# A change to a kernel

A Trainium2 kernel in raw Bass. Each change is traced through the code before it is run; then its result is given, and at the end why.

## The inputs

From the reference program:

~~~python
kernel_name = 'mk_perceiver_d2_seqx_r8_8d0760'
~~~

The reference program's inputs, by name, type and shape:

~~~text
x: float32 [32, 64, 256]
ctx_512: float32 [32, 1601, 64]
L0_xattn_Wq: float32 [256, 256]
L0_xattn_Wkv_expand: float32 [512, 64]
L0_xattn_Wout: float32 [256, 256]
L0_attn_Wq: float32 [256, 256]
L0_attn_bq: float32 [256]
L0_attn_Wk: float32 [256, 256]
L0_attn_bk: float32 [256]
L0_attn_Wv: float32 [256, 256]
L0_attn_bv: float32 [256]
L0_attn_Wo: float32 [256, 256]
L0_attn_bo: float32 [256]
L0_ffn_w1: float32 [1024, 256]
L0_ffn_w2: float32 [256, 1024]
L1_xattn_Wq: float32 [2048, 256]
L1_xattn_w_kc_q: float32 [16, 128, 192]
L1_xattn_w_kc_kv: float32 [16, 128, 64]
L1_xattn_W_qr: float32 [16, 192, 64]
L1_xattn_W_kr: float32 [16, 64, 64]
L1_xattn_Wo: float32 [256, 2048]
L1_attn_Wq: float32 [256, 256]
L1_attn_Wk: float32 [256, 256]
L1_attn_Wv: float32 [256, 256]
L1_attn_Wo: float32 [256, 256]
L1_ffn_gate_w: float32 [16, 256]
L1_ffn_sgate_w: float32 [1, 256]
L1_ffn_w13: float32 [16, 352, 256]
L1_ffn_w2: float32 [16, 256, 176]
L1_ffn_shared_gate_up_w: float32 [1408, 256]
L1_ffn_shared_down_w: float32 [256, 704]
~~~

## The kernel

This version passes the check below. Parts that the changes do not touch are left out, as marked.

~~~python
import math
from contextlib import ExitStack
from itertools import product
import numpy as np
import concourse.bass as bass
from concourse import mybir
F32 = mybir.dt.float32
F32R = mybir.dt.float32r
BF16 = mybir.dt.bfloat16
ALU = mybir.AluOpType
ACT = mybir.ActivationFunctionType
AX = mybir.AxisListType
P = 128
B, S, D = 32, 64, 256
NT = B * S // P
DC = D // P
H, DH = 16, 16
NP = H // 2
SLOTS = 2
# ... lines 20 to 22 left out
DCX = 64
FF = 1024
ROUND = 1.5 * 2.0 ** 23
LOWEST = -(2.0 - 2.0 ** -7) * 2.0 ** 127
LEAD = 2
class Steps:
    def __init__(self, engine, sem):
        self.engine, self.sem, self.base, self.n = engine, sem, 0, 0
# ... lines 31 to 40 left out
def rounds(engine, first, order, start=lambda r: None):
# ... lines 42 to 54 left out
def staggered(engine, first, body, start=lambda r: None):
    def at(r, g, ahead):
        return r + (g + ahead) // SLOTS, (g + ahead) % SLOTS
    for stage, tile in first:
        stage(*at(0, 0, tile))
    peel = -(-max(ahead for _, ahead in body) // SLOTS)
    with engine.Fori(0, ROUNDS - peel) as r:
        start(r)
        for g in range(SLOTS):
            for stage, ahead in body:
                stage(*at(r, g, ahead))
    start(ROUNDS - peel)
    for r in range(ROUNDS - peel, ROUNDS):
        for g in range(SLOTS):
# ... lines 69 to 75 stand in the diff
    stats = [sb(f"{name}_stats{g}", [P, 6]) for g in G]
    mv = [sb(f"{name}_mv{g}", [P, 3]) for g in G]
    rstd = [sb(f"{name}_rstd{g}", [P, 1]) for g in G]
    xn = [sb(f"{name}_xn{g}", [P, D]) for g in G]
    xnT = [sb(f"{name}_xnT{g}", [P, DC, P]) for g in G]
    qT = [sb(f"{name}_qT{g}", [P, DC, P]) for g in G]
    kbd = [sb(f"{name}_kbd{g}", [P, DC, 4, P]) for g in G]
    vbd = [sb(f"{name}_vbd{g}", [P, 2, NP, 2 * DH]) for g in G]
    prob = [sb(f"{name}_prob{g}", [P, H, S]) for g in G]
# ... lines 85 to 88 left out
    front = [pb(f"{name}_front{g}", [P, 512]) for g in G]
# ... lines 90 to 93 left out
    if kind == "bias":
        added = sb(f"{name}_added", [P, D])
        bk4 = sb(f"{name}_bk4", [P, DC, 4])
# ... lines 97 to 106 left out
    s_qk = sem("attention_qk_made")
# ... lines 108 to 119 left out
    s_y = sem("attention_out_made")
    s_x = sem("attention_x_updated")
    s_zero = sem("attention_zeros_set")
    s_bo = sem("attention_bias_made")
# ... lines 124 to 129 stand in the diff
    def is_first(r):
        return isinstance(r, int) and r == 0
    def upto(r, g):
        return r * SLOTS + before + g + 1
# ... lines 134 to 145 stand in the diff
                        pool.wait_ge(s_qk, two_before(r, g))
                        pool.wait_ge(s_v, two_before(r, g))
                        pool.tensor_copy(ctxT[g][:, :], w["ctx"][:, bass.ds((r * SLOTS + g) * P, P)])\
                            .then_inc(s_ctx, 1)
                    pool.wait_ge(s_var, upto(r, g))
                    pool.tensor_tensor(rstd[g][:, :], mv[g][:, 1:2], const["minus_half"][:, 0:1], ALU.pow)\
                        .then_inc(s_rstd, 1)
# ... lines 153 to 158 stand in the diff
            if nth == 0:
                pe.sem_inc(s_qk, LEAD)
                pe.sem_inc(s_v, LEAD)
            def turn_x(r, g):
# ... lines 163 to 168 stand in the diff
            def bank_free(r, g):
                if not (isinstance(r, int) and r * SLOTS + g < 3):
                    pe.wait_ge(s_x, two_before(r, g) - 1)
            def project_qk(r, g):
                if kind != "rope":
                    bank_free(r, g)
                pe.wait_ge(s_xTc, upto(r, g))
# ... lines 176 to 184 left out
                else:
                    pe.wait_ge(s_ctx, upto(r, g))
# ... lines 187 to 193 left out
                last.then_inc(s_qk, 1)
# ... lines 195 to 208 left out
            def turn_qk(r, g):
                bank_free(r, g)
                pe.wait_ge(s_qkc, r * SLOTS + g + 1)
                for c in range(2 * DC):
                    last = pe.transpose(front[g][:, c * P:(c + 1) * P], qk[g][:, c * P:(c + 1) * P], ident[:, :])
# ... lines 214 to 219 stand in the diff
                for c in range(DC):
                    for u in range(2):
                        rows = slice(S * u, S * u + S)
# ... lines 223 to 227 left out
            def turn_probs(r, g):
                pe.wait_ge(s_exp, upto(r, g))
# ... lines 230 to 233 left out
            def values(r, g):
                pe.wait_ge(s_pTc, upto(r, g))
# ... lines 236 to 246 left out
            def out(r, g):
                last_tile = isinstance(r, int) and r * SLOTS + g == NT - 1
                pe.wait_ge(s_on, upto(r, g))
                pe.wait_ge(s_vc, upto(r, g) if last_tile else upto(r, g) + 1)
                for c in range(DC):
# ... lines 252 to 258 stand in the diff
                                     start=(c == 0), stop=(c == DC - 1))
                last.then_inc(s_bo, 1)
                pe.wait_ge(s_boc, 1)
            if kind == "rope":
                staggered(pe, ((turn_x, 0), (turn_x, 1), (project_qk, 0), (project_qk, 1), (turn_qk, 0), (turn_qk, 1),
# ... lines 264 to 273 left out
        def _(act):
            def keep_xT(r, g):
                act.wait_ge(s_xT, upto(r, g))
                act.copy(xnT[g][:, :, :], front[g][:, 0:D]).then_inc(s_xTc, 1)
            def keep_v(r, g):
                act.wait_ge(s_v, LEAD + upto(r, g))
                if is_first(r):
                    act.wait_ge(s_zero, SLOTS * (nth + 1))
# ... lines 282 to 284 left out
            def keep_qk(r, g):
                if kind == "rope":
                    act.wait_ge(s_qkT, r * SLOTS + g + 1)
                else:
                    act.wait_ge(s_qk, LEAD + upto(r, g))
                if kind == "bias":
                    if is_first(r) and g == 0:
                        act.wait_ge(s_boc, 1)
# ... lines 293 to 302 stand in the diff
                    for i in range(4):
                        last = act.activation(kbd[g][:, :, i, :], kT, ACT.Identity, scale=head4[:, i:i + 1])
                last.then_inc(s_kbd, 1)
            def exps(r, g):
                act.wait_ge(s_shift, upto(r, g))
                act.activation(prob[g][:, :, :], prob[g][:, :, :], ACT.Exp, scale=DH ** -0.5).then_inc(s_exp, 1)
            def keep_probT(r, g):
# ... lines 310 to 315 stand in the diff
                          ((keep_probT, 0), (keep_xT, 3), (exps, 1), (keep_qk, 2), (keep_v, 2)))
            else:
                staggered(act, ((keep_xT, 0), (keep_xT, 1), (keep_qk, 0), (keep_v, 0), (keep_qk, 1), (keep_v, 1),
                                (exps, 0)),
                          ((keep_probT, 0), (keep_xT, 2), (exps, 1), (keep_qk, 2), (keep_v, 2)))
        @block.vector
        def _(dve):
# ... lines 323 to 334 stand in the diff
                step.done(dve.bn_aggr(mv[g][:, 0:2], stats[g][:, :]))
                dve.tensor_scalar(mv[g][:, 1:2], mv[g][:, 1:2], EPS, None, ALU.add).then_inc(s_var, 1)
            def normalise(r, g):
                x = x_all[:, bass.ds(r * SLOTS + g, 1), :]
                dve.wait_ge(s_rstd, upto(r, g))
                if not is_first(r):
                    dve.wait_ge(s_xT, upto(r - 1, g))
# ... lines 342 to 347 stand in the diff
                sn = w["sin"][:, :].rearrange("p (n e) -> p n e", e=2)
                dve.tensor_tensor(t1[g][:, :], front[g][:, :], w["cos"][:, :], ALU.mult)
                dve.tensor_tensor(t2p[:, :, 0], fp[:, :, 1], sn[:, :, 0], ALU.mult)
                step.done(dve.tensor_tensor(t2p[:, :, 1], fp[:, :, 0], sn[:, :, 1], ALU.mult))
                dve.tensor_tensor(qk[g][:, :], t1[g][:, :], t2[g][:, :], ALU.add).then_inc(s_qkc, 1)
            def shift(r, g):
                dve.wait_ge(s_sc, upto(r, g))
# ... lines 355 to 358 left out
            def scale_heads(r, g):
                dve.wait_ge(s_o, upto(r, g))
                step.done(dve.reciprocal(rden[g][:, :], score[g][:, 0, D:2 * D]))
                dve.tensor_tensor(headsT[g][:, :, :], score[g][:, 0, 0:D].rearrange("p (c t) -> p c t", c=DC),
                                  rden[g][:, :].rearrange("p (c t) -> p c t", c=DC), ALU.mult).then_inc(s_on, 1)
            def update_x(r, g):
                dve.wait_ge(s_y, upto(r, g))
                if kind == "bias":
                    dve.wait_ge(s_xb, r * SLOTS + g + 1)
                x = x_all[:, bass.ds(r * SLOTS + g, 1), :].rearrange("p a (b d) -> p (a b) d", b=2)
                dve.tensor_tensor(x, vps[1 - g][:, :, P:D], x, ALU.add).then_inc(s_x, 1)
            def start(r):
                step.start(r * SLOTS * tile_steps + steps_before + steps_ahead)
            step.start(steps_before)
            if kind == "rope":
# ... lines 374 to 379 stand in the diff
                                (shift, 0), (gather, 3)),
                          ((shift, 1), (normalise, 3), (scale_heads, 0), (gather, 4), (update_x, 0)),
                          start)
    return steps_before + NT * tile_steps
CH, CK, CQ = 16, 128, 192
HALF = CQ // 2
CP = CH // 2
QW = CP * S
SKP = 1608
KQ = SKP // 4
NKT = -(-SK // P)
# ... lines 391 to 394 left out
def context_weights(sb, prep_sb, sem, a):
    kept = (sb("cx_wbig", [P, DC, CP, 2 * CQ]), sb("cx_mw", [P, CP, 2, 3, DCX]), sb("cx_wvo", [P, CP, D]))
    tables = (sb("cx_tab", [P, 2, 3, S]), sb("cx_kcos", [P, NKT, DCX]), sb("cx_ksin", [P, NKT, DCX]))
# ... lines 398 to 400 left out
    arrived = {kind: (sem(f"cx_{kind}_loaded"), 32) for kind in ("big", "rotated", "values")}
    arrived["tables"] = (sem("cx_tables_loaded"), 48)
    raw = {key: prep_sb(f"cx_{key}", shape) for key, shape in shapes.items()}
    pairs = [(raw[key][tuple(slice(None) for _ in shape)], a[f"cx_{key}"], arrived[kinds[key]][0])
# ... lines 405 to 409 left out
def absorbing_jobs(raw, wbig, mw, wvo):
    wq, wkcq, wqrT, wkrT, wkckv, woT = (raw[key] for key in ("wq", "wkcq", "wqrT", "wkrT", "wkckv", "woT"))
    def big(pe, o, n):
        j, c = divmod(n, DC)
        for e in range(2):
            last = pe.matmul(o[:, e * CQ:(e + 1) * CQ], wq[:, 2 * j + e, c * P:(c + 1) * P],
                             wkcq[:, 2 * j + e, :], start=True, stop=True)
        return last
    def rotated(pe, o, j):
        wide = [(0, 0, slice(0, P), slice(0, P)), (1, 2, slice(0, P), slice(0, P))]
        narrow = [(0, 1, slice(0, 64), slice(P, CQ)), (1, 1, slice(64, P), slice(P, CQ))]
        for pieces in (wide, narrow) if j % 2 == 0 else (narrow, wide):
            for cs, (e, tile, rows, cols) in product(range(2), pieces):
                at = (cs * 3 + tile) * DCX
                last = pe.matmul(o[rows, at:at + DCX], wqrT[:, 2 * j + e, cs, cols], wkrT[:, 2 * j + e, :],
                                 start=True, stop=True)
        return last
    def values(pe, o, j):
        for e in range(2):
            last = pe.matmul(o[DCX * e:DCX * e + DCX, 0:D], wkckv[:, 2 * j + e, :], woT[:, 2 * j + e, :],
                             start=True, stop=True)
        return last
    jobs = [(big, n, wbig[:, n % DC, n // DC, :], 2 * CQ, "big") for n in range(CP * DC)]
# ... lines 433 to 439 stand in the diff
    kr = sb("cx_kr", [P, NKT, DCX])
    khl = sb("cx_khl", [P, NKT, 2, DCX])
    kp = [sb(f"cx_kp{i}", [P, SKT], F32R) for i in range(2)]
# ... lines 443 to 450 left out
    rstd = sb("cx_rstd", [P, 1])
    xn = sb("cx_xn", [P, D])
    xnT = sb("cx_xnT", [P, DC, P])
# ... lines 454 to 460 stand in the diff
    mhalf = sb("cx_mhalf", [P, PIECES // 2, 2])
    nmax = sb("cx_nmax", [P, PIECES // 2])
    nmh = sb("cx_nmh", [P, PIECES // 2], BF16)
# ... lines 464 to 507 left out
    s_x = sem("cx_x_updated")
# ... lines 509 to 541 left out
    def is_first(n):
        return isinstance(n, int) and n == 0
    with nc.Block() as block:
        @block.sync
        def _(sp):
            def fetch(n):
                sp.dma_start(ctx[:, :, :], a["cx_ctxN"][bass.ds(n, 1), :, :, :]).then_inc(s_ctx, 16)
                sp.dma_start(ctxr[:, :, :], a["cx_ctxrN"][bass.ds(n, 1), :, :, :]).then_inc(s_ctx, 16)
            def move(n, e):
                sp.wait_ge(s_kp, KROUNDS * (n + 1))
                if not isinstance(n, int) or n >= 2:
                    sp.wait_ge(s_st, (n - 1) * 2 * NKT)
                sp.dma_start(k1[e][:, :].bitcast(F32), kp[e][:, 0:SKP].bitcast(F32)).then_inc(s_kd[e], 16)
                sp.dma_start(k2[e][0:DCX, :].bitcast(F32), kp[e][0:DCX, 0:SKP].bitcast(F32)).then_inc(s_kd[e], 16)
            def before():
                fetch(0)
                sp.wait_ge(s_kr, 1)
                fetch(1)
                sp.wait_ge(s_set, 6)
                move(0, 0)
                sp.wait_ge(s_kr, 2)
                fetch(2)
            def batch(n, t, e, more, next, far):
                if next:
                    move(n + 1, 1 - e)
                if far:
                    sp.wait_ge(s_kr, n + 3)
                    fetch(n + 3)
            batches(sp, before, batch)
        @block.gpsimd
        def _(pool):
            def rotate(n, part):
# ... lines 574 to 576 left out
                else:
                    pool.tensor_tensor(ctxr[:, :, :], ctxr[:, :, :], ksin[:, :, :], ALU.mult).then_inc(s_rope, 1)
            def sum_keys(n):
# ... lines 580 to 582 left out
                pool.tensor_tensor(kr[:, :, :], ctx[:, :, :], ctxr[:, :, :], ALU.add).then_inc(s_kr, 1)
# ... lines 584 to 586 left out
            def root(t):
                pool.wait_ge(s_var, t + 1)
                pool.tensor_tensor(rstd[:, :], mv[:, 1:2], const["minus_half"][:, 0:1], ALU.pow).then_inc(s_rstd, 1)
            def add(n, kt):
# ... lines 591 to 597 left out
                pool.tensor_tensor(acc[rows, :, :], sofar, prob[slot(kt)][rows, :, :], ALU.add).then_inc(s_acc, 1)
# ... lines 599 to 632 left out
        def _(pe):
# ... lines 634 to 756 left out
            def batch(n, t, e, more, next, far):
                for kt in range(NKT):
# ... lines 759 to 784 left out
                    if 0 <= kt - TURN_AT < KROUNDS and more:
                        if kt == TURN_AT and not is_first(n):
                            if e == 0:
                                pe.wait_ge(s_x, t)
# ... lines 789 to 795 left out
        def _(act):
# ... lines 797 to 830 left out
            def exps(n, kt):
                rows = slice(0, nk(kt))
                for p in range(2):
# ... lines 834 to 843 left out
                    act.activation(prob[slot(kt)][rows, p, :], st[p][rows, :], ACT.Exp).then_inc(s_exp, 1)
# ... lines 845 to 893 left out
        def _(dve):
            step = Steps(dve, s_dve)
            def gather(t, base):
# ... lines 897 to 901 left out
                dve.tensor_scalar(mv[:, 1:2], mv[:, 1:2], EPS, None, ALU.add).then_inc(s_var, 1)
            def normalise(t):
# ... lines 904 to 907 left out
                dve.tensor_scalar(xn[:, :], x, mv[:, 0:1], rstd[:, 0:1], ALU.subtract, ALU.mult).then_inc(s_xn, 1)
# ... lines 909 to 944 left out
            def scale_heads(n, e):
                dve.wait_ge(s_rcp, 2 * n + 2)
                dve.wait_ge(s_avk, n + 1)
                dve.tensor_tensor(heads[:, :, e, :], summed[:, :, :], misc[:, :].rearrange("p (j s) -> p j s", s=S),
                                  ALU.mult).then_inc(s_hd, 1)
            def update_x(t):
                dve.wait_ge(s_out, t + 1)
                x = x_all[:, bass.ds(t, 1), :]
                dve.tensor_tensor(x, misc[:, 0:D].unsqueeze(1), x, ALU.add).then_inc(s_x, 1)
            def before():
# ... lines 955 to 957 left out
                dve.tensor_copy(identb[:, :], ident[:, :]).then_inc(s_one, 1)
# ... lines 959 to 1001 left out
def context_layout(inp, a, rows, spread):
# ... lines 1003 to 1018 left out
    tab = np.stack([cos.T, sin.T], axis=0)
# ... lines 1020 to 1022 left out
    sin = sin * np.where(np.arange(DCX) < DCX // 2, -1.0, 1.0).astype(f)
    at = np.minimum(np.arange(SKT), SK - 1)
    def tiles(m):
        return np.moveaxis(m[..., at, :].reshape(m.shape[:-2] + (NKT, P, DCX)), -2, -3)
# ... lines 1027 to 1033 stand in the diff
    w1T = sb("f0_w1T", [P, DC, FF], BF16)
    w2T = sb("f0_w2T", [P, FC, D], BF16)
    s1row = sb("f0_s1row", [P, FF])
    s2row = sb("f0_s2row", [P, D])
    bias = sb("f0_round", [P, 2])
    with ExitStack() as prep:
        def psb(nm, shape, dt=F32):
# ... lines 1041 to 1048 stand in the diff
        q2 = psb("f0_q2", [P, DC, FF], BF16)
        diag = psb("f0_diag", [P, FC + DC, P])
        ones = psb("f0_ones", [P, P])
        w1ps = ppb("f0_w1ps", [P, DC, FF], BF16)
# ... lines 1053 to 1059 stand in the diff
        s_clip = sem("f0_w_clipped")
        s_q = sem("f0_w_quantised")
        s_diag = sem("f0_w_diagonals")
        s_ps = sem("f0_w_turned")
        s_rows = sem("f0_scale_rows")
        s_kept = sem("f0_w_kept")
        order = ((w2, q2, FC, DC, FF), (w1, q1, 0, FC, D))
# ... lines 1067 to 1074 stand in the diff
            def _(dve):
                step = Steps(dve, s_step)
                dve.memset(ones[:, :], 1.0)
                dve.memset(bias[:, 0:1], ROUND)
                dve.memset(bias[:, 1:2], -ROUND)
                for m, (w, q, lo, n, width) in enumerate(order):
                    sc, rc = asum[:, lo:lo + n], rec[:, lo:lo + n]
                    dve.wait_ge(s_load[m], 16)
                    step.done(dve.tensor_reduce(sc, w[:, :, :], AX.X, ALU.add, apply_absolute_value=True))
                    step.done(dve.tensor_scalar(sc, sc, 1.0 / width, 1e-5, ALU.mult, ALU.max))
                    dve.reciprocal(rc, sc).then_inc(s_scale, 1)
                for m, (w, q, lo, n, width) in enumerate(order):
                    for i in range(n):
                        last = dve.tensor_scalar(diag[:, lo + i, :], ident[:, :], asum[:, lo + i:lo + i + 1], None,
                                                 ALU.mult)
                    last.then_inc(s_diag, 1)
                    dve.wait_ge(s_scaled, m + 1)
                    dve.tensor_scalar(w[:, :, :], w[:, :, :], ROUND + 1.0, ROUND - 1.0, ALU.min, ALU.max)\
                        .then_inc(s_clip, 1)
                dve.wait_ge(s_ps, 1)
                dve.tensor_copy(w2T[:, :, :], w2ps[:, :, :])
                dve.wait_ge(s_rows, 1)
                dve.tensor_copy(s2row[:, :], s2ps[:, :])
                dve.wait_ge(s_ps, 2)
                dve.tensor_copy(w1T[:, 0, :], w1ps[:, 0, :]).then_inc(s_kept, 1)
            @block.scalar
            def _(act):
                for m, (w, q, lo, n, width) in enumerate(order):
                    act.wait_ge(s_scale, m + 1)
                    for i in range(n):
                        last = act.activation(w[:, i, :], w[:, i, :], ACT.Identity, bias=bias[:, 0:1],
                                              scale=rec[:, lo + i:lo + i + 1])
                    last.then_inc(s_scaled, 1)
                    act.wait_ge(s_clip, m + 1)
                    act.activation(q[:, :, :], w[:, :, :], ACT.Identity, bias=bias[:, 1:2]).then_inc(s_q, 1)
                act.wait_ge(s_rows, 2)
                act.copy(s1row[:, :], s1ps[:, :])
                act.wait_ge(s_ps, 2)
                act.copy(w1T[:, 1, :], w1ps[:, 1, :]).then_inc(s_kept, 1)
            @block.tensor
            def _(pe):
                pe.wait_ge(s_diag, 1)
                for i in range(DC):
                    last = pe.matmul(s2ps[:, i * P:(i + 1) * P], ones[:, :], diag[:, FC + i, :], start=True, stop=True)
                last.then_inc(s_rows, 1)
                pe.wait_ge(s_q, 1)
                for i in range(FC):
                    for c in range(DC):
                        last = pe.transpose(w2ps[:, i, c * P:(c + 1) * P], q2[:, c, i * P:(i + 1) * P], identb[:, :])
                last.then_inc(s_ps, 1)
                pe.wait_ge(s_diag, 2)
                for i in range(FC):
                    last = pe.matmul(s1ps[:, i * P:(i + 1) * P], ones[:, :], diag[:, i, :], start=True, stop=True)
                last.then_inc(s_rows, 1)
                pe.wait_ge(s_q, 2)
                for i in range(FC):
                    for c in range(DC):
                        last = pe.transpose(w1ps[:, c, i * P:(i + 1) * P], q1[:, i, c * P:(c + 1) * P], identb[:, :])
                last.then_inc(s_ps, 1)
    stats = [sb(f"f0_stats{g}", [P, 6]) for g in G]
    mv = [sb(f"f0_mv{g}", [P, 3]) for g in G]
    rstd = [sb(f"f0_rstd{g}", [P, 1]) for g in G]
    xn = [sb(f"f0_xn{g}", [P, D]) for g in G]
    amax = [sb(f"f0_amax{g}", [P, 2]) for g in G]
    inv = [sb(f"f0_inv{g}", [P, 2]) for g in G]
# ... lines 1140 to 1147 stand in the diff
    up = [pb(f"f0_up{g}", [P, FF]) for g in G]
    turned = [pb(f"f0_turned{g}", [P, FC, P], BF16) for g in G]
    down = pb("f0_down", [P, SLOTS, D])
    made = pb("cx_made", [P, 512])
# ... lines 1152 to 1166 left out
    s_x = sem("f0_x_updated")
# ... lines 1168 to 1174 left out
    with nc.Block() as block:
        @block.sync
        def _(sp):
            sp.wait_ge(*arrived["tables"])
        @block.gpsimd
        def _(pool):
            def root(t):
                pool.wait_ge(s_var, t + 1)
                pool.tensor_tensor(rstd[t % 2][:, :], mv[t % 2][:, 1:2], const["minus_half"][:, 0:1], ALU.pow)\
                    .then_inc(s_rstd, 1)
            def update_x(t):
                pool.wait_ge(s_ch, t + 1)
                x = x_all[:, t, :]
                pool.tensor_tensor(x, x, change[t % 2][:, :], ALU.add).then_inc(s_x, 1)
            for t in range(3):
                root(t)
            for t in range(NT):
                if t > 0:
                    update_x(t - 1)
                if t + 3 < NT:
                    root(t + 3)
            update_x(NT - 1)
        @block.tensor
        def _(pe):
# ... lines 1199 to 1227 left out
            def make(n):
                product, j, _, _, kind = jobs[n]
                pe.wait_ge(*arrived[kind])
# ... lines 1231 to 1247 left out
        def _(act):
# ... lines 1249 to 1251 left out
            def gelu(t):
                act.wait_ge(s_hid, t + 1)
                act.activation(hid[t % 2][:, :], hid[t % 2][:, :], ACT.Gelu_apprx_tanh).then_inc(s_gelu, 1)
            def round_hidden(t):
# ... lines 1256 to 1258 left out
                act.activation(scaled[t % 2][:, :], hid[t % 2][:, :], ACT.Identity, bias=bias[:, 0:1],
                               scale=inv[t % 2][:, 1:2]).then_inc(s_scd, 1)
# ... lines 1261 to 1265 left out
            def keep(n):
                _, _, kept, w, _ = jobs[n]
                act.wait_ge(s_made, n + 1)
                act.copy(kept, made[:, 0:w]).then_inc(s_keep, 1)
# ... lines 1270 to 1284 left out
        def _(dve):
# ... lines 1286 to 1291 left out
            def gather(t):
# ... lines 1293 to 1295 left out
                dve.tensor_scalar(mv[t % 2][:, 1:2], mv[t % 2][:, 1:2], EPS, None, ALU.add).then_inc(s_var, 1)
# ... lines 1297 to 1307 left out
            def unscale(t):
# ... lines 1309 to 1311 left out
                dve.scalar_tensor_tensor(out=hid[t % 2][:, :], in0=up[t % 2][:, :], scalar=back[t % 2][:, 0:1],
                                         in1=s1row[:, :], op0=ALU.mult, op1=ALU.mult).then_inc(s_hid, 1)
# ... lines 1314 to 1324 left out
            def change_x(t):
                dve.wait_ge(s_down, t + 1)
                if t >= 2:
                    dve.wait_ge(s_x, t - 1)
                dve.scalar_tensor_tensor(out=change[t % 2][:, :], in0=down[:, t % 2, :], scalar=back[t % 2][:, 1:2],
                                         in1=s2row[:, :], op0=ALU.mult, op1=ALU.mult).then_inc(s_ch, 1)
# ... lines 1331 to 1354 left out
GW = GT * P
CE = E + 1
PARTS = 3
def experts_weights(sb, a):
# ... lines 1359 to 1361 left out
    before = sb("moe_before", [P, E, E])
    owner = sb("moe_owner", [P, NFC, P])
    pairs = [(wr[:, :, :], a["moe_wr"]), (before[:, :, :], a["moe_before"])]
# ... lines 1365 to 1368 left out
def experts_mlp(nc, sb, pb, sem, x_all, const, out, wgu, wd, wr, before, owner):
    ident, identb = const["ident"], const["identb"]
# ... lines 1371 to 1387 left out
    RING = 3
# ... lines 1389 to 1394 left out
    front = pb("moe_front", [P, GW])
# ... lines 1396 to 1416 left out
    s_x = sem("moe_x_updated")
# ... lines 1418 to 1434 left out
    with nc.Block() as block:
        @block.sync
        def _(sp):
            for g in range(NG):
                sp.wait_ge(s_x, (g + 1) * GT)
                sp.dma_start(out[g * GW:(g + 1) * GW, :].rearrange("(t p) d -> p t d", p=P),
                             x_all[:, g * GT:(g + 1) * GT, :]).then_inc(s_out, 16)
            sp.wait_ge(s_out, 16 * NG)
        @block.gpsimd
        def _(pool):
            for g in range(NG):
                for half in range(2):
                    tiles = slice(2 * half, 2 * half + 2)
                    pool.wait_ge(s_var, 2 * g + half + 1)
                    pool.tensor_tensor(rstd[:, tiles], mv[:, tiles, 1],
                                       const["minus_half"][:, 0:1].broadcast_to([P, 2]), ALU.pow).then_inc(s_rstd, 1)
        @block.tensor
        def _(pe):
# ... lines 1453 to 1503 left out
            def down_product(g, k):
                n = chunk(g, k)
                pe.wait_ge(s_hid, n + 1)
                if k == 0 and g > 0:
                    pe.wait_ge(s_x, g * GT)
# ... lines 1509 to 1541 left out
        def _(act):
            def keep_xT(g, half):
# ... lines 1544 to 1551 left out
            def router_exp(g):
# ... lines 1553 to 1556 left out
                act.activation(rw[:, :, E:CE], logit[:, :, E:CE], ACT.Exp, scale=-1.0).then_inc(s_rx, 1)
            def keep_coefficients(g):
# ... lines 1559 to 1561 left out
                act.copy(coefT[g % 2][:, :], front[:, :]).then_inc(s_cTc, 1)
            def silus(g, k):
                n = chunk(g, k)
                act.wait_ge(s_gate, n + 1)
                if n >= RING:
                    act.wait_ge(s_gated, n - RING + 1)
                act.activation(silu[n % RING][:, :], gate[n % 2][:, :], ACT.Silu).then_inc(s_silu, 1)
# ... lines 1569 to 1584 left out
        def _(dve):
# ... lines 1586 to 1588 left out
            def gather(g, half):
# ... lines 1590 to 1596 left out
                tiles = mv[:, 2 * half:2 * half + 2, 1]
                dve.tensor_scalar(tiles, tiles, EPS, None, ALU.add).then_inc(s_var, 1)
            def normalise(g, half):
# ... lines 1600 to 1602 left out
                for i in (2 * half, 2 * half + 1):
                    dve.tensor_scalar(xn[:, i, :], x_all[:, g * GT + i, :], mv[:, i, 0:1], rstd[:, i:i + 1],
                                      ALU.subtract, ALU.mult).then_inc(s_xn, 1)
# ... lines 1606 to 1637 left out
            def gated_product(g, k):
# ... lines 1639 to 1643 left out
                dve.tensor_tensor(gated[n % 2][:, :], silu[n % RING][:, :], share[:, :], ALU.mult).then_inc(s_gated, 1)
            def hidden(g, k):
# ... lines 1646 to 1648 left out
                if n >= RING:
                    dve.wait_ge(s_down, n - RING + 1)
                dve.tensor_tensor(hidT[n % RING][:, :], gated[n % 2][:, :], up[n % 2][:, :], ALU.mult)\
                    .then_inc(s_hid, 1)
            def update_x(g):
                dve.wait_ge(s_down, chunk(g, NFC))
                for i in range(GT):
                    x = x_all[:, g * GT + i, :]
                    dve.tensor_tensor(x, acc[:, i, :], x, ALU.add).then_inc(s_x, 1)
# ... lines 1658 to 1684 left out
def more_layout(inp, a, rows, spread):
# ... lines 1686 to 1696 left out
    a["moe_wgu"] = np.stack(wgu).reshape(2, NFC, P, DC, P).transpose(4, 1, 0, 3, 2)
    wd = np.concatenate([inp["L1_ffn_w2"].transpose(0, 2, 1).reshape(E * FE, D), inp["L1_ffn_shared_down_w"].T,
                         np.zeros((NFC * P - NF, D), f)], axis=0)
    a["moe_wd"] = wd.reshape(NFC, P, D).transpose(1, 0, 2)
# ... lines 1701 to 1719 stand in the diff
        def _(sp):
            sp.wait_ge(sem_loaded, 16 * len(pairs))
def attention_weights(sb, a, phase, kind):
    shapes = {"o": [P, DC, D]}
    if kind == "context":
        shapes |= {"q": [P, DC, D], "k": [DCX, D], "v": [DCX, 2, P], "ctx": [DCX, B * S]}
    else:
        shapes |= {"qk": [P, DC, 2 * D], "v": [P, DC, 2, P]}
    if kind == "bias":
        shapes |= {"bq": [P, DC], "bk": [P, DC], "bv": [P, DC], "bo": [P, D]}
    if kind == "rope":
        shapes |= {"cos": [P, 2 * D], "sin": [P, 2 * D]}
    w = {key: sb(f"{phase}_w{key}", shape) for key, shape in shapes.items()}
    return w, [(w[key][tuple(slice(None) for _ in shape)], a[f"{phase}_{key}"]) for key, shape in shapes.items()]
def perceiver(nc, a, out):
    with ExitStack() as whole:
        semaphores = {}
        def sem(name):
            if name not in semaphores:
                semaphores[name] = whole.enter_context(nc.semaphore(name))
            return semaphores[name]
        def holder(stack):
            def sb(name, shape, dt=F32):
                return stack.enter_context(nc.sbuf_tensor(name, shape, dt))
            def pb(name, shape, dt=F32):
                return stack.enter_context(nc.psum_tensor(name, shape, dt))
            return sb, pb
        sb, _ = holder(whole)
        x_all = sb("x_all", [P, NT, D])
        const = {
            "ident": sb("ident", [P, P]),
            "mask": sb("mask", [P, S]),
            "head4": sb("head4", [P, 4]),
# ... lines 1753 to 1791 stand in the diff
    f = np.float32
    def rows(m):
        n, k = m.shape
# ... lines 1795 to 1814 left out
    for ph, src in (("a1", "L0_attn"), ("a2", "L1_attn")):
# ... lines 1816 to 1840 left out
~~~

## The check

Each version is built for the chip and then run in the instruction-level simulator with its race detector on. The run must end, and the outputs must be finite and agree with the reference within bounds. A version can fail by a data race, a semaphore race, a deadlock, NaN or inf, wrong values, a read of memory that it has not written, or a refusal by the build. The simulator fills memory that was never written with NaN and refuses most reads of bytes that still belong to an earlier tile. The race detector takes semaphore waits and drains, with what follows from them, as order. Queue order serves between TensorE's matmuls and transposes, except in the row-tile case below; on another engine it does not order a compute instruction's write after an earlier compute instruction's read, whatever the distance. It also counts as data races, when nothing orders them, two engines on one PSUM bank and 32-partition quadrant, reads included; two matmuls from different row tiles of one tiling mode into one bank and quadrant; and two Pool instructions in which different Q7 cores both read or both write the same 16 partitions, the cores being counted from each operand's start partition. A wait on an engine's compute instruction covers its earlier compute instructions. Most reads of SBUF or PSUM bytes last written under another tensor's name are refused, padding included.

## Change 1, to the kernel above

~~~diff
--- before.py
+++ after.py
@@ -69,7 +69,7 @@
             for stage, ahead in body:
                 if r * SLOTS + g + ahead < NT:
                     stage(*at(r, g, ahead))
-def small_attention(nc, sb, pb, sem, kind, name, w, x_all, const, nth, steps_before):
+def small_attention(nc, sb, pb, sem, kind, name, w, x_all, const, nth, steps_before, loaded, later=()):
     ident, identb, maskb, head4, onesbd = (const[k] for k in ("ident", "identb", "maskb", "head4", "onesbd"))
     G = range(SLOTS)
     before = nth * NT
@@ -124,6 +124,8 @@
     s_boc = sem("attention_bias_kept")
     s_xb = sem("attention_bias_added")
     s_dve = sem("attention_dve_step")
+    s_kbd2 = sem("attention_second_k_spread")
+    s_x_loaded = [sem("x_front_loaded"), sem("x_rest_loaded")]
     F = 3 if kind == "rope" else 2
     tile_steps = 5 if kind == "rope" else 4
     steps_ahead = 2 * (F + 2) + (F if kind == "rope" else 0) + 1
@@ -134,12 +136,16 @@
     def two_before(r, g):
         return LEAD + r * SLOTS + before + g - 1
     with nc.Block() as block:
+        @block.sync
+        def _(sp):
+            for dst, src, arrived in later:
+                sp.dma_start(dst, src).then_inc(arrived, 16)
         @block.gpsimd
         def _(pool):
             for g in G:
                 pool.memset(vbd[g][:, :, :, :], 0.0).then_inc(s_zero, 1)
-            if kind == "bias":
-                pool.wait_ge(s_boc, 1)
+            if kind == "context":
+                pool.wait_ge(*loaded)
             with pool.Fori(0, ROUNDS) as r:
                 for g in G:
                     if kind == "context":
@@ -153,6 +159,7 @@
                     if kind == "bias":
                         x = x_all[:, bass.ds(r * SLOTS + g, 1), :]
                         pool.wait_ge(s_xn, upto(r, g))
+                        pool.wait_ge(s_boc, 1)
                         pool.tensor_tensor(x, x, added[:, :].unsqueeze(1), ALU.add).then_inc(s_xb, 1)
         @block.tensor
         def _(pe):
@@ -163,6 +170,8 @@
                 pe.wait_ge(s_xn, upto(r, g))
                 if not is_first(r):
                     pe.wait_ge(s_kbd, upto(r - 1, g))
+                    if kind == "bias":
+                        pe.wait_ge(s_kbd2, r * SLOTS + g - 1)
                 for c in range(DC):
                     last = pe.transpose(front[g][:, c * P:(c + 1) * P], xn[g][:, c * P:(c + 1) * P], ident[:, :])
                 last.then_inc(s_xT, 1)
@@ -214,6 +223,8 @@
                 last.then_inc(s_qkT, 1)
             def scores(r, g):
                 pe.wait_ge(s_kbd, upto(r, g))
+                if kind == "bias":
+                    pe.wait_ge(s_kbd2, r * SLOTS + g + 1)
                 for u in range(2):
                     pe.matmul(score[g][:, u, :], identb[:, :], maskb[:, :].unsqueeze(1).broadcast_to([P, 8, S]),
                               start=True, stop=False, skip_group_check=True)
@@ -252,7 +263,9 @@
                     last = pe.matmul(vps[1 - g][:, :, P:D], headsT[g][:, c, :], w["o"][:, c, :],
                                      start=(c == 0), stop=(c == DC - 1))
                 last.then_inc(s_y, 1)
-            pe.wait_ge(s_zero, SLOTS * (nth + 1))
+            if kind != "bias":
+                pe.wait_ge(s_zero, SLOTS * (nth + 1))
+            pe.wait_ge(*loaded)
             if kind == "bias":
                 for c in range(DC):
                     last = pe.matmul(front[0][:, 0:D], w["bv"][:, c:c + 1].broadcast_to([P, P]), w["o"][:, c, :],
@@ -293,10 +306,9 @@
                     for c in range(DC):
                         act.activation(qT[g][:, c, :], front[g][:, c * P:(c + 1) * P], ACT.Identity,
                                        bias=w["bq"][:, c:c + 1])
-                    for c in range(DC):
-                        for i in range(4):
-                            last = act.activation(kbd[g][:, c, i, :], front[g][:, D + c * P:D + (c + 1) * P],
-                                                  ACT.Identity, bias=bk4[:, c, i:i + 1], scale=head4[:, i:i + 1])
+                    for i in range(4):
+                        last = act.activation(kbd[g][:, 0, i, :], front[g][:, D:D + P], ACT.Identity,
+                                              bias=bk4[:, 0, i:i + 1], scale=head4[:, i:i + 1])
                 else:
                     act.copy(qT[g][:, :, :], front[g][:, 0:D])
                     kT = front[g][:, D:2 * D].rearrange("p (c t) -> p c t", c=DC)
@@ -310,6 +322,8 @@
                 act.wait_ge(s_pT, upto(r, g))
                 act.copy(probT[g][:, 0:4, :], score[g][:, 0, :])
                 act.copy(probT[g][:, 4:8, :], score[g][:, 1, :]).then_inc(s_pTc, 1)
+            if kind == "bias":
+                act.wait_ge(*loaded)
             if kind == "rope":
                 staggered(act, ((keep_xT, 0), (keep_xT, 1), (keep_qk, 0), (keep_qk, 1), (keep_v, 0), (keep_v, 1),
                                 (keep_xT, 2), (exps, 0)),
@@ -323,12 +337,21 @@
             step = Steps(dve, s_dve)
             if nth == 0:
                 dve.sem_inc(s_x, LEAD)
-            if kind == "bias":
+            def make_biases(r, g):
+                dve.wait_ge(*loaded)
                 dve.tensor_tensor(bk4[:, :, :], w["bk"][:, :].unsqueeze(2).broadcast_to([P, DC, 4]),
                                   head4[:, :].unsqueeze(1).broadcast_to([P, DC, 4]), ALU.mult)
                 dve.wait_ge(s_bo, 1)
                 dve.tensor_tensor(added[:, :], front[0][:, 0:D], w["bo"][:, :], ALU.add).then_inc(s_boc, 1)
+            def spread_k(r, g):
+                dve.wait_ge(s_qk, LEAD + upto(r, g))
+                for i in range(4):
+                    last = dve.tensor_scalar(kbd[g][:, 1, i, :], front[g][:, D + P:D + 2 * P], w["bk"][:, 1:2],
+                                             head4[:, i:i + 1], ALU.add, ALU.mult)
+                last.then_inc(s_kbd2, 1)
             def gather(r, g):
+                if nth == 0:
+                    dve.wait_ge(s_x_loaded[0 if is_first(r) else 1], 16)
                 x = x_all[:, bass.ds(r * SLOTS + g, 1), :]
                 step.done(dve.bn_stats(stats[g][:, :], x))
                 dve.memset(mv[0][:, 2:3], 0.0)
@@ -342,6 +365,8 @@
                 dve.tensor_scalar(xn[g][:, :], x, mv[g][:, 0:1], rstd[g][:, 0:1], ALU.subtract, ALU.mult)\
                     .then_inc(s_xn, 1)
             def turn(r, g):
+                if is_first(r) and g == 0:
+                    dve.wait_ge(*loaded)
                 dve.wait_ge(s_qk, LEAD + upto(r, g))
                 t2p = t2[g][:, :].rearrange("p (n e) -> p n e", e=2)
                 fp = front[g][:, :].rearrange("p (n e) -> p n e", e=2)
@@ -374,6 +399,11 @@
                 staggered(dve, ((gather, 0), (gather, 1), (normalise, 0), (normalise, 1), (gather, 2), (normalise, 2),
                                 (turn, 0), (turn, 1), (turn, 2), (gather, 3), (normalise, 3), (shift, 0), (gather, 4)),
                           ((shift, 1), (normalise, 4), (scale_heads, 0), (turn, 3), (gather, 5), (update_x, 0)),
+                          start)
+            elif kind == "bias":
+                staggered(dve, ((gather, 0), (gather, 1), (make_biases, 0), (normalise, 0), (normalise, 1), (gather, 2),
+                                (normalise, 2), (spread_k, 0), (spread_k, 1), (shift, 0), (gather, 3)),
+                          ((shift, 1), (normalise, 3), (scale_heads, 0), (spread_k, 2), (gather, 4), (update_x, 0)),
                           start)
             else:
                 staggered(dve, ((gather, 0), (gather, 1), (normalise, 0), (normalise, 1), (gather, 2), (normalise, 2),
@@ -433,7 +463,7 @@
     jobs += [(rotated, j, mw[:, j, :, :, :], 6 * DCX, "rotated") for j in range(CP)]
     jobs += [(values, j, wvo[:, j, :], D, "values") for j in range(CP)]
     return jobs
-def context_attention(nc, sb, pb, sem, a, x_all, const, wbig, mw, wvo, tab, kcos, ksin):
+def context_attention(nc, sb, pb, sem, a, x_all, const, room, wbig, mw, wvo, tab, kcos, ksin):
     ident = const["ident"]
     ctx = sb("cx_ctx", [P, NKT, DCX])
     ctxr = sb("cx_ctxr", [P, NKT, DCX])
@@ -454,7 +484,7 @@
     TURNS = 4
     turn = [sb(f"cx_turn{i}", [P, 2, 3, 2, S]) for i in range(TURNS)]
     RING = 4
-    prob = [sb(f"cx_prob{i}", [P, 2, QW]) for i in range(RING + 1)]
+    prob = [place.rearrange("p (u q) -> p u q", u=2) for place in room] + [sb("cx_prob4", [P, 2, QW])]
     acc = sb("cx_acc", [P, 2, QW])
     ones = sb("cx_ones", [P, DCX])
     identb = sb("cx_identb", [P, P], BF16)
@@ -1027,7 +1057,7 @@
     a["cx_kcos"], a["cx_ksin"] = tiles(cos), tiles(sin)
     a["cx_ctxN"] = tiles(inp["ctx_512"])
     a["cx_ctxrN"] = tiles(np.roll(inp["ctx_512"], DCX // 2, axis=2))
-def quantised_mlp(nc, sb, pb, sem, a, x_all, const, later, jobs, arrived):
+def quantised_mlp(nc, sb, pb, sem, w1, w2, s_load, x_all, const, later, jobs, arrived):
     ident, identb = const["ident"], const["identb"]
     G = range(SLOTS)
     FC = FF // P
@@ -1041,8 +1071,6 @@
             return prep.enter_context(nc.sbuf_tensor(nm, shape, dt))
         def ppb(nm, shape, dt=F32):
             return prep.enter_context(nc.psum_tensor(nm, shape, dt))
-        w1 = psb("f0_w1", [P, FC, D])
-        w2 = psb("f0_w2", [P, DC, FF])
         asum = psb("f0_asum", [P, FC + DC])
         rec = psb("f0_rec", [P, FC + DC])
         q1 = psb("f0_q1", [P, FC, D], BF16)
@@ -1053,7 +1081,6 @@
         w2ps = ppb("f0_w2ps", [P, FC, D], BF16)
         s1ps = ppb("f0_s1ps", [P, FF])
         s2ps = ppb("f0_s2ps", [P, D])
-        s_load = [sem("f0_w2_loaded"), sem("f0_w1_loaded")]
         s_step = sem("f0_prep_step")
         s_scale = sem("f0_w_scales")
         s_scaled = sem("f0_w_scaled")
@@ -1067,8 +1094,6 @@
         with nc.Block() as block:
             @block.sync
             def _(sp):
-                sp.dma_start(w2[:, :, :], a["f0_w2"]).then_inc(s_load[0], 16)
-                sp.dma_start(w1[:, :, :], a["f0_w1"]).then_inc(s_load[1], 16)
                 for dst, src, loaded in later:
                     sp.dma_start(dst, src).then_inc(loaded, 16)
             @block.vector
@@ -1140,8 +1165,8 @@
     back = [sb(f"f0_back{g}", [P, 2]) for g in G]
     y1 = [sb(f"f0_y1{g}", [P, D], BF16) for g in G]
     y1T = [sb(f"f0_y1T{g}", [P, DC, P], BF16) for g in G]
-    hid = [sb(f"f0_hid{g}", [P, FF]) for g in G]
-    scaled = [sb(f"f0_scaled{g}", [P, FF]) for g in G]
+    hid = [w1[:, 4 * g:4 * g + 4, :].rearrange("p i d -> p (i d)") for g in G]
+    scaled = [w2[:, g, :] for g in G]
     y2 = [sb(f"f0_y2{g}", [P, FF], BF16) for g in G]
     y2T = [sb(f"f0_y2T{g}", [P, FC, P], BF16) for g in G]
     change = [sb(f"f0_change{g}", [P, D]) for g in G]
@@ -1701,19 +1726,6 @@
     owner = np.minimum(np.arange(NFC * P) // FE, E)[None, :] == np.arange(CE)[:, None]
     owner = np.concatenate([np.tile(owner, (PARTS, 1)), np.zeros((P - PARTS * CE, NFC * P), bool)], axis=0)
     a["moe_owner"] = owner.astype(f).reshape(P, NFC, P)
-def load(nc, sem_loaded, pairs, sem_later=None, later=()):
-    with nc.Block() as block:
-        @block.sync
-        def _(sp):
-            for dst, src in pairs[0::2]:
-                sp.dma_start(dst, src).then_inc(sem_loaded, 16)
-            for dst, src in later:
-                sp.dma_start(dst, src).then_inc(sem_later, 16)
-            sp.wait_ge(sem_loaded, 16 * len(pairs))
-        @block.scalar
-        def _(act):
-            for dst, src in pairs[1::2]:
-                act.dma_start(dst, src).then_inc(sem_loaded, 16)
 def await_load(nc, sem_loaded, pairs):
     with nc.Block() as block:
         @block.sync
@@ -1753,39 +1765,68 @@
             "onesbd": sb("onesbd", [P, 2 * DH]),
             "minus_half": sb("minus_half", [P, 1]),
         }
-        pairs = [(x_all[:, :, :], a["x"].rearrange("(t p) d -> p t d", p=P))]
-        pairs += [(const[k][:, :], a[k]) for k in const]
-        load(nc, sem("s_const_loaded"), pairs)
-        const |= {"identb": sb("identb", [P, P], BF16), "maskb": sb("maskb", [P, S], BF16)}
-        with nc.Block() as block:
-            @block.vector
-            def _(dve):
-                dve.tensor_copy(const["identb"][:, :], const["ident"][:, :])
-                dve.tensor_copy(const["maskb"][:, :], const["mask"][:, :]).then_inc(sem("s_const_cast"), 1)
+        casts = {"identb": sb("identb", [P, P], BF16), "maskb": sb("maskb", [P, S], BF16)}
+        tiles = a["x"].rearrange("(t p) d -> p t d", p=P)
+        s_x, s_const = [sem("x_front_loaded"), sem("x_rest_loaded")], sem("s_const_loaded")
+        s_a0, s_a1, s_a2 = sem("s_a0_loaded"), sem("s_a1_loaded"), sem("s_a2_loaded")
+        w2, a2_pairs = attention_weights(sb, a, "a2", "rope")
+        a2_pairs = [(dst, src, s_a2) for dst, src in a2_pairs]
+        f0_w1, f0_w2 = sb("f0_w1", [P, FF // P, D]), sb("f0_w2", [P, DC, FF])
+        f0_loaded = [sem("f0_w2_loaded"), sem("f0_w1_loaded")]
+        f0_pairs = [(f0_w2[:, :, :], a["f0_w2"], f0_loaded[0]), (f0_w1[:, :, :], a["f0_w1"], f0_loaded[1])]
         steps = 0
-        for nth, (phase, kind) in enumerate((("a0", "context"), ("a1", "bias"))):
+        with ExitStack() as early:
+            w0, pairs0 = attention_weights(holder(early)[0], a, "a0", "context")
+            w1, pairs1 = attention_weights(holder(early)[0], a, "a1", "bias")
+            with nc.Block() as block:
+                @block.sync
+                def _(sp):
+                    sp.dma_start(x_all[:, 0:4, :], tiles[:, 0:4, :]).then_inc(s_x[0], 16)
+                    for dst, src in pairs0[0::2]:
+                        sp.dma_start(dst, src).then_inc(s_a0, 16)
+                    sp.dma_start(x_all[:, 4:NT, :], tiles[:, 4:NT, :]).then_inc(s_x[1], 16)
+                    for dst, src in pairs1:
+                        sp.dma_start(dst, src).then_inc(s_a1, 16)
+                    sp.wait_ge(s_const, 16 * len(const))
+                @block.scalar
+                def _(act):
+                    for k in const:
+                        act.dma_start(const[k][:, :], a[k]).then_inc(s_const, 16)
+                    for dst, src in pairs0[1::2]:
+                        act.dma_start(dst, src).then_inc(s_a0, 16)
+                @block.vector
+                def _(dve):
+                    dve.wait_ge(s_const, 16 * len(const))
+                    dve.tensor_copy(casts["identb"][:, :], const["ident"][:, :])
+                    dve.tensor_copy(casts["maskb"][:, :], const["mask"][:, :]).then_inc(sem("s_const_cast"), 1)
+            const |= casts
             with ExitStack() as stack:
                 sb, pb = holder(stack)
-                w, pairs = attention_weights(sb, a, phase, kind)
-                load(nc, sem(f"s_{phase}_loaded"), pairs)
-                steps = small_attention(nc, sb, pb, sem, kind, phase, w, x_all, const, nth, steps)
+                steps = small_attention(nc, sb, pb, sem, "context", "a0", w0, x_all, const, 0, steps,
+                                        (s_a0, 16 * len(pairs0)))
+            with ExitStack() as stack:
+                sb, pb = holder(stack)
+                steps = small_attention(nc, sb, pb, sem, "bias", "a1", w1, x_all, const, 1, steps,
+                                        (s_a1, 16 * len(pairs1)), f0_pairs)
         with ExitStack() as later_stack, ExitStack() as prep:
             later_sb, later_pb = holder(later_stack)
             kept, tables, raw, later, arrived = context_weights(later_sb, holder(prep)[0], sem, a)
             with ExitStack() as stack:
                 sb, pb = holder(stack)
-                quantised_mlp(nc, sb, pb, sem, a, x_all, const, later, absorbing_jobs(raw, *kept), arrived)
+                quantised_mlp(nc, sb, pb, sem, f0_w1, f0_w2, f0_loaded, x_all, const, later + a2_pairs,
+                              absorbing_jobs(raw, *kept), arrived)
             prep.close()
-            context_attention(nc, later_sb, later_pb, sem, a, x_all, const, *kept, *tables)
+            room = [f0_w1[:, 4 * i:4 * i + 4, :].rearrange("p i d -> p (i d)") for i in range(2)]
+            room += [f0_w2[:, i, :] for i in range(2)]
+            context_attention(nc, later_sb, later_pb, sem, a, x_all, const, room, *kept, *tables)
         with ExitStack() as later_stack:
             later_sb, later_pb = holder(later_stack)
             kept, later_pairs = experts_weights(later_sb, a)
             sem_later = sem("s_moe_loaded")
             with ExitStack() as stack:
                 sb, pb = holder(stack)
-                w, pairs = attention_weights(sb, a, "a2", "rope")
-                load(nc, sem("s_a2_loaded"), pairs, sem_later, later_pairs)
-                small_attention(nc, sb, pb, sem, "rope", "a2", w, x_all, const, 2, steps)
+                small_attention(nc, sb, pb, sem, "rope", "a2", w2, x_all, const, 2, steps,
+                                (s_a2, 16 * len(a2_pairs)), [(dst, src, sem_later) for dst, src in later_pairs])
             await_load(nc, sem_later, later_pairs)
             experts_mlp(nc, later_sb, later_pb, sem, x_all, const, out, *kept)
 def _layout(inp):
~~~

### Trace

1. The hunks in order.
- `small_attention` gains `loaded` and `later`, plus semaphores `s_kbd2` and `s_x_loaded`.
- A new sync block issues the `later` DMAs. Pool waits for `loaded` in the context kind only, and its `s_boc` wait moves into the loop.
- PE: `turn_x` and `scores` wait on `s_kbd2`; the `s_zero` wait goes for the bias kind; `loaded` is awaited.
- Act: `keep_qk` now writes only `kbd[g][:, 0]` for bias; it waits for `loaded`.
- DVE: `make_biases` becomes a stage, `spread_k` writes `kbd[g][:, 1]` from `front[g]`, `gather` waits for x, `turn` waits for `loaded`, and bias gets its own schedule.
- `context_attention` takes four `prob` slots from `room`.
- `quantised_mlp` receives `w1`, `w2` and `s_load`; `hid` and `scaled` become views of them.
- `load` is removed; `perceiver` loads early, in one block and through `later`.

2. Loading of x. `gather(0,0)` and `gather(0,1)` read tiles 0 and 1 after `x_front_loaded` reaches 16, and that DMA carries tiles 0 to 3. `(gather, 2)` maps to r=1, g=0, so `is_first` is false and it waits for `x_rest_loaded`. Tiles 2 and 3 were waited for through semaphore 0 by the earlier gathers on the same engine. Inside the loop every call waits for the rest. The a1 phase has no wait, but the a0 block has by then waited for both. Closed.

3. Loading of weights. The context kind has five pairs, so `loaded` is 80: three DMAs on SP (o, k, ctx) and two on Act. Each waiter asks for the full total. PE and Pool wait, and in the printed lines Act and DVE read no `w` in the context kind. In the bias kind PE, Act (`bq`) and DVE (`bk`, `bo`) each wait. In the rope kind PE waits, and DVE waits in `turn(0,0)` before reading cos and sin. The constants: SP and DVE wait for 16 * len(const) in the loading block, before `const |= casts`. Closed.

4. The bias start. Can PE and DVE wait on each other? PE awaits `loaded`, multiplies into `front[0]`, increments `s_bo`, then waits for `s_boc` at 1. DVE runs gather 0, gather 1, then `make_biases`, which waits for `s_bo` and increments `s_boc`. Neither gather depends on PE in this phase. Pool raises `s_rstd` without awaiting `s_boc`, then awaits it before reading `added`. No cycle.

5. The removed `s_zero` wait on PE. Pool memsets `vbd`, and Act's `keep_v` in round 0 waits for `SLOTS * (nth + 1)` = 4 before writing it. PE's use of `vbd` follows Act, and `out` names `s_vc` too. The order follows through Act.

6. `s_kbd2` counts. `spread_k(r, g)` raises it to r*2+g+1. `scores(0,0)` waits for 1 and `scores(0,1)` for 2; `turn_x(1,0)` waits for 1 and `turn_x(1,1)` for 2; at r=5, g=0, `turn_x` waits for 9, which is the count after `spread_k(4,0)`. The value (k + bk) * head4 equals the former k * head4 + bk4. The numbers agree, and chunk 0 plus chunk 1 cover all of `kbd`.

7. `front[g]` shared by two readers. It is `pb(f"{name}_front{g}", [P, 512])` in F32: 512 * 4 = 2048 bytes, exactly one bank, all four quadrants. Act in the bias branch waits for `s_qk` at `LEAD + upto(r, g)` and then reads `front[g][:, c * P:(c + 1) * P]` twice and `front[g][:, D:D + P]` four times. DVE in `spread_k` opens with `dve.wait_ge(s_qk, LEAD + upto(r, g))`, the same count, and reads `front[g][:, D + P:2 * D]` four times. Is there an order between these reads?

8. Test for tile 0 of a1. `upto(0,0)` is 1*NT + 1 = 17, so both wait for 19. Act's predecessors are `keep_xT` 0 and 1, then the `s_boc` wait; DVE's are `gather` 0 to 2, `make_biases` and `normalise` 0 to 2. `s_boc` orders only the older read of `front[0]` by DVE. DVE does not wait for `s_kbd` in `spread_k`, and Act waits for no `s_kbd2` before its reads. Both are released by the same PE increment; tile 1 repeats it with count 20.

9. Could a later chain order them? `scores` awaits both `s_kbd` and `s_kbd2`, but that is after both read. In the body, Act's `(keep_qk, 2)` follows `exps` of the next tile and DVE's `(spread_k, 2)` follows `scale_heads`; neither awaits the other's reads of the tile concerned. The columns are disjoint, but the Trainium skill's PSUM page says ScalarE and VectorE on the same bank and quadrant collide even when both only read and even at disjoint columns. The check counts this as a data race. The fault stands.

10. `prob` in `room`. The slot size is 2 * CP * S = 2 * 8 * 64 = 1024 fp32; `f0_w1[:, 4*i:4*i+4, :]` is 4 * 256 = 1024 and `f0_w2[:, i, :]` is FF = 1024. There are four places plus `cx_prob4`, five as before. The names stay `f0_w1` and `f0_w2`, whose bytes are theirs alone. Shapes hold.

11. `hid` and `scaled` overwrite the raw weights. The preparation block ends before the main block, and its readers of `w` finish through `s_q`, which PE awaits. `s_load[0]` matches `w2`, first in `order`. These hold.

12. Space. Context attention gains a2's 12 KiB (2+4+2+2+2) and f0's 16 KiB, and loses 16 KiB of `prob`. The experts phase gains 28 KiB. The totals rest on lines left out, so no verdict comes from them.

13. Weighing. The unordered Act and DVE reads of `front[g]` occur in every bias tile and are released by one increment, so they do not depend on the schedule. They come in phase a1, before the later reuse of memory matters. The forecast is a PSUM bank conflict reported as a data race; the residual doubt is the unseen space total.

Verdict before the run: it fails with a data race (chance of passing: 5 in 100).

### Result

The version failed with a data race.

~~~text
PsumBankConflict: PSUM bank conflict (core 0): Activation READ(a1_front0) and the earlier DVE READ(a1_front0) both use PSUM bank 0, partitions 0-31, and nothing orders them: the earlier instruction is DVE instruction #183 and engine Activation is only synchronized with DVE instructions through #174.
Prior Instruction I-1523 : DVE TensorScalarPtr out=[dt.float32@a1_kbd0_set+896:[[1024, 128], [1, 128]]] in=[dt.float32@a1_front0_set+384:[[512, 128], [1, 128]], dt.float32@a1_wbk_set+1:[[2, 128], [1, 1]], dt.float32@head4_set+3:[[4, 128], [1, 1]]] op0=AluOpType.add reverse0=False op1=AluOpType.mult reverse1=False apply_transpose=False is_tensor_scalar_addr=False is_scalar_tensor_tensor=False is_tensor_tensor_scan=False negate_second_output=False  update:S[attention_second_k_spread]++1
Current Instruction I-1398 : ACT Activation wait:S[attention_bias_kept]>=1 out=[dt.float32@a1_qT0_set:[[256, 128], [1, 128]]] in=[dt.float32@a1_front0_set:[[512, 128], [1, 128]], dt.float32@a1_wbq_set:[[2, 128], [1, 1]], 1, 0] func=ActivationFunctionType.Identity 
~~~

## Trying a fix

Steps 7 to 9 found this fault: DVE #183, the last `spread_k(0, 0)` read of `a1_front0`, against Activation's first `qT` read; Activation knows DVE only through #174. `spread_k` must await `s_kbd`, raised after Act's last read; the reverse order would delay Act instead.

~~~diff
--- before.py
+++ after.py
@@ -345,5 +345,5 @@
                 dve.tensor_tensor(added[:, :], front[0][:, 0:D], w["bo"][:, :], ALU.add).then_inc(s_boc, 1)
             def spread_k(r, g):
-                dve.wait_ge(s_qk, LEAD + upto(r, g))
+                dve.wait_ge(s_kbd, upto(r, g))
                 for i in range(4):
                     last = dve.tensor_scalar(kbd[g][:, 1, i, :], front[g][:, D + P:D + 2 * P], w["bk"][:, 1:2],
~~~

Act raises `s_kbd` once per tile after all six reads of `front[g]`, having awaited `s_qk`, so PE's order still reaches DVE. `turn_x` awaits `s_kbd2` before the bank is rewritten. No cycle shows: Act's earlier stages in the body need only `shift` of the next tile and work that `scale_heads` already required. The unseen space total, or a fault in a later phase, remains the main risk. Chance of passing: 85 in 100.

The patched version passed the check.

The patched version passed, though it was not run on a chip. It cures the fault: each DVE read of the projections now follows Act's. It gives up the overlap of the two engines' reads of one tile's projections; the split stays. The argument that there is no cycle rests partly on the left-out PE schedule; `(keep_xT, 2)` also needs `normalise` of its tile, which the try does not name and which stands earlier on DVE. "must await" is too strong, since the opposite order would also separate the reads. The other hunks passed together; none was proven alone.

## Why change 1 failed

Two engines' reads of one PSUM bank and quadrant need an order between them; disjoint columns or one shared producer count give none. The rule is the check's, and the Trainium skill's PSUM page agrees, reads against reads included. In the kernel before change 1, Activation alone read these projections in the bias phase.

On a chip the result would be harmed when the reads overlap: the page measured ScalarE and VectorE reads of one bank and quadrant raising `PSUM_COLLISION` with mostly wrong data. This kernel was not run on a chip.

The trace in hindsight. Steps 7 to 9 decided it, and step 8 picked the tile that failed. Step 4 is loose: Pool raises `s_rstd` before awaiting `s_boc` only for the first tile; there is still no cycle, since `make_biases` precedes `normalise` on DVE. Step 5 rests partly on the left-out body of `values`, and step 12 rightly drew nothing from unseen totals. The patched version keeps the loading, `room` and the removed `s_zero` wait, and passed, which settles those doubts for the simulator.

To carry over. When PSUM accesses move to another engine, check that something orders the two engines' accesses to each bank and quadrant they share, reads against reads included, since a shared producer semaphore and disjoint columns do not.
